# A change to a kernel

A Trainium2 kernel in Tile for eight cores. Each change is traced through the code before it is run; then its result is given, and at the end why.

## The inputs

From the reference program:

~~~python
kernel_name = 'mk_adaln_ffn_d1_seqx_r4_4d2ea3'
~~~

The reference program's inputs, by name, type and shape, before any split over the cores:

~~~text
x: bfloat16 [8, 256, 512]
cond_2048: bfloat16 [8, 512]
L0_cond_W_emb: bfloat16 [512, 1024]
L0_cond_b_emb: bfloat16 [1024]
L0_cond_g_norm: bfloat16 [512]
L0_cond_W_qkv: bfloat16 [512, 1536]
L0_cond_g_q: bfloat16 [32]
L0_cond_g_k: bfloat16 [32]
L0_cond_W_out: bfloat16 [512, 512]
L0_ffn_w1: bfloat16 [1408, 512]
L0_ffn_w2: bfloat16 [512, 1408]
L0_ffn_w3: bfloat16 [1408, 512]
~~~

## The kernel

This version passes the check below.

~~~python
from concourse import mybir
from concourse.kernels.custom_comms.operand import get_peer_info
from concourse.libnrt import ArmIdentity
BF16 = mybir.dt.bfloat16
F16 = mybir.dt.float16
F32 = mybir.dt.float32
ALU = mybir.AluOpType
ACT = mybir.ActivationFunctionType
AX = mybir.AxisListType
ENG = mybir.EngineType
CORES = ("core_a", "core_b", "hbm")
GROUPS = [list(range(8))]
MAGIC = 1536.0
NW = 1408 * 512
PIECES = [(0, slice(0, 512)), (1, slice(0, 256)), (1, slice(256, 512))]
def input_shard_spec():
    return {
        "x": (CORES, None, None),
        "cond_2048": (CORES, None),
        "L0_ffn_w1": (CORES, None),
        "L0_ffn_w2": (CORES, None),
        "L0_ffn_w3": (CORES, None),
    }
def kernel(tc, ins, outs):
    nc = tc.nc
    x_d, cond_d = ins["x"], ins["cond_2048"]
    wemb_d, bemb_d, gn_d = ins["L0_cond_W_emb"], ins["L0_cond_b_emb"], ins["L0_cond_g_norm"]
    wqkv_d, gq_d, gk_d, wout_d = ins["L0_cond_W_qkv"], ins["L0_cond_g_q"], ins["L0_cond_g_k"], ins["L0_cond_W_out"]
    w1_d, w2_d, w3_d = ins["L0_ffn_w1"], ins["L0_ffn_w2"], ins["L0_ffn_w3"]
    out = outs[0]
    logical_pa = {a.logical: a.pa for a in (ArmIdentity(k, n=128) for k in range(128))}
    with tc.sbuf_pool(name="c", bufs=1) as cp, \
            tc.sbuf_pool(name="wk", bufs=2) as wk, \
            tc.psum_pool(name="pq", bufs=2) as pq, \
            tc.psum_pool(name="ps", bufs=2) as ps, \
            tc.psum_pool(name="pt", bufs=2) as pt, \
            tc.manual_schedule(engines={ENG.PE, ENG.Activation, ENG.DVE}):
        cvec = cp.tile([4, 128], BF16, name="cvec")
        nc.scalar.dma_start(out=cvec[:], in_=cond_d[0].rearrange("(a b) -> a b", b=128))
        x_sb = cp.tile([128, 2, 512], BF16, name="x_sb")
        nc.sync.dma_start(out=x_sb[:], in_=x_d[0].rearrange("(t p) d -> p t d", p=128))
        gvec = cp.tile([12, 128], BF16, name="gvec")
        nc.scalar.dma_start(out=gvec[0:4, :], in_=gn_d[:].rearrange("(a b) -> a b", b=128))
        nc.scalar.dma_start(out=gvec[4:12, :], in_=bemb_d[:].rearrange("(a b) -> a b", b=128))
        wemb = cp.tile([128, 4, 1024], BF16, name="wemb")
        we_r = wemb_d[:, :].rearrange("(b p) c -> p b c", p=128)
        for i in range(2):
            nc.sync.dma_start(out=wemb[:, :, i * 512:(i + 1) * 512], in_=we_r[:, :, i * 512:(i + 1) * 512])
        wqkv = cp.tile([128, 4, 1536], BF16, name="wqkv")
        wq_r = wqkv_d[:, :].rearrange("(b p) c -> p b c", p=128)
        def load_qk(h):
            for c in range(2):
                cs = slice(c * 512 + h * 256, c * 512 + h * 256 + 256)
                nc.sync.dma_start(out=wqkv[:, :, cs], in_=wq_r[:, :, cs])
        load_qk(0)
        w13s = cp.tile([88, 2, 2, 512], BF16, name="w13s")
        w2s = cp.tile([64, 1408], BF16, name="w2s")
        nc.sync.dma_start(out=w13s[:, 0], in_=w1_d[:, :].rearrange("(i p) d -> p i d", p=88))
        nc.sync.dma_start(out=w13s[:, 1], in_=w3_d[:, :].rearrange("(i p) d -> p i d", p=88))
        nc.sync.dma_start(out=w2s[:], in_=w2_d[:, :])
        load_qk(1)
        nc.sync.dma_start(out=wqkv[:, :, 1024:1536], in_=wq_r[:, :, 1024:1536])
        wout = cp.tile([128, 4, 512], BF16, name="wout")
        nc.sync.dma_start(out=wout[:], in_=wout_d[:, :].rearrange("(b p) c -> p b c", p=128))
        warm = cp.tile([128, 512], BF16, name="warm")
        nc.vector.memset(warm[:], 0.0)
        onesb = cp.tile([128, 128], BF16, name="onesb")
        nc.vector.memset(onesb[:], 1.0)
        ident = cp.tile([128, 128], BF16, name="ident")
        nc.gpsimd.affine_select(out=ident[:], in_=onesb[:], pattern=[[-1, 128]], compare_op=ALU.is_equal,
                                fill=0.0, base=0, channel_multiplier=1)
        qvec = cp.tile([2, 4, 32], BF16, name="qvec")
        nc.gpsimd.dma_start(out=qvec[0:1], in_=gq_d[None, None, :].broadcast_to([1, 4, 32]))
        nc.gpsimd.dma_start(out=qvec[1:2], in_=gk_d[None, None, :].broadcast_to([1, 4, 32]))
        ones = cp.tile([128, 128], F32, name="ones")
        nc.vector.memset(ones[:], 1.0)
        eps6 = cp.tile([128, 1], F32, name="eps6")
        nc.vector.memset(eps6[:], 1e-6)
        magic = cp.tile([128, 1], F32, name="magic")
        nc.vector.memset(magic[:], MAGIC)
        nmagic = cp.tile([128, 1], F32, name="nmagic")
        nc.vector.memset(nmagic[:], -MAGIC)
        ident16 = cp.tile([128, 128], F16, name="ident16")
        nc.gpsimd.tensor_copy(out=ident16[:], in_=ident[:])
        ind = cp.tile([128, 28], BF16, name="ind")
        nc.vector.memset(ind[:], 0.0)
        e4 = cp.tile([128, 4], BF16, name="e4")
        nc.vector.memset(e4[:], 1.0 / 32)
        e5 = cp.tile([128, 4], BF16, name="e5")
        nc.gpsimd.affine_select(out=e5[:], in_=e4[:], pattern=[[-32, 4]], compare_op=ALU.is_ge,
                                fill=0.0, base=0, channel_multiplier=1)
        nc.gpsimd.affine_select(out=ind[:, 12:16], in_=e5[:], pattern=[[32, 4]], compare_op=ALU.is_ge,
                                fill=0.0, base=31, channel_multiplier=-1)
        ones_big = cp.tile([16, 512], F16, name="ones_big")
        nc.vector.memset(ones_big[:], 1.0)
        bc = cp.tile([16, 4, 4, 32], F16, name="bc")
        nc.gpsimd.affine_select(out=bc[:].rearrange("p a b c -> p (a b) c"),
                                in_=ones_big[:].rearrange("p (a c) -> p a c", c=32),
                                pattern=[[-1, 16], [0, 32]],
                                compare_op=ALU.is_equal, fill=0.0, base=0, channel_multiplier=1)
        sums = cp.tile([128, 4], F32, name="sums")
        nc.vector.memset(sums[:], 0.0)
        v_sb = cp.tile([128, 2, 16, 33], BF16, name="v_sb")
        nc.gpsimd.memset(v_sb[:, :, :, 32:33], 1.0)
        nc.scalar.preload_act_table_set("natural_log_exp_and_others")
        def keep_warm(n, pool=None, tag="s"):
            w_ps = (pool or ps).tile([128, 512], F32, name="w_ps", tag=tag)
            for _ in range(n):
                nc.tensor.matmul(w_ps[:], lhsT=warm[:, 0:128], rhs=warm[:], start=True, stop=True)
        keep_warm(8)
        ssq = cp.tile([128, 2], F32, name="ssq")
        xr = cp.tile([128, 2, 512], BF16, name="xr")
        xrs = cp.tile([128, 2], F32, name="xrs")
        xln = cp.tile([128, 2], F32, name="xln")
        for t in range(2):
            junk = wk.tile([128, 512], BF16, name="junk", tag="junk")
            nc.scalar.activation(out=junk[:], in_=x_sb[:, t, :], func=ACT.Square, accum_out=ssq[:, t:t + 1])
        nc.scalar.activation(out=xln[:], in_=ssq[:], func=ACT.Ln, scale=1.0 / 512, bias=eps6[:])
        nc.scalar.activation(out=xrs[:], in_=xln[:], func=ACT.Exp, scale=-0.5)
        c_ps = pt.tile([128, 4], BF16, name="c_ps", tag="t")
        nc.tensor.transpose(c_ps[:], cvec[:], ident[0:4, 0:4])
        keep_warm(4)
        cond_b = cp.tile([128, 4], BF16, name="cond_b")
        nc.vector.tensor_copy(out=cond_b[:], in_=c_ps[:])
        xTa_ps = pt.tile([128, 3, 2, 128], BF16, name="xTa_ps", tag="t")
        xTb_ps = pt.tile([128, 2, 128], BF16, name="xTb_ps", tag="t")
        xT_ps = [xTa_ps[:, 0], xTa_ps[:, 1], xTa_ps[:, 2], xTb_ps[:]]
        xnT = cp.tile([128, 4, 256], BF16, name="xnT")
        for t in range(2):
            nc.vector.tensor_scalar(out=xr[:, t, :], in0=x_sb[:, t, :], scalar1=xrs[:, t:t + 1], scalar2=None,
                                    op0=ALU.mult)
            for b in range(4):
                nc.tensor.transpose(xT_ps[b][:, t, :], xr[:, t, b * 128:(b + 1) * 128], ident[:])
        ss_ps = pq.tile([128, 8], F32, name="ss_ps", tag="q")
        for c in range(8):
            for b in range(4):
                nc.tensor.matmul(ss_ps[:, c:c + 1], lhsT=wemb[:, b, c * 128:(c + 1) * 128],
                                 rhs=cond_b[:, b:b + 1], start=b == 0, stop=b == 3)
        g_ps = pq.tile([128, 12], BF16, name="g_ps", tag="q")
        nc.tensor.transpose(g_ps[:], gvec[:], ident[0:12, 0:12])
        gb = cp.tile([128, 12], F32, name="gb")
        nc.vector.tensor_copy(out=gb[:], in_=g_ps[:])
        ss = cp.tile([128, 8], F32, name="ss")
        nc.vector.tensor_tensor(out=ss[:], in0=ss_ps[:], in1=gb[:, 4:12], op=ALU.add)
        a_sc = cp.tile([128, 4], F32, name="a_sc")
        nc.vector.scalar_tensor_tensor(out=a_sc[:], in0=ss[:, 0:4], scalar=1.0, in1=gb[:, 0:4],
                                       op0=ALU.add, op1=ALU.mult)
        keep_warm(5)
        for b in range(3):
            nc.vector.tensor_scalar(out=xnT[:, b, :], in0=xT_ps[b].rearrange("p t c -> p (t c)"),
                                    scalar1=a_sc[:, b:b + 1], scalar2=ss[:, 4 + b:5 + b],
                                    op0=ALU.mult, op1=ALU.add)
        nc.scalar.activation(out=xnT[:, 3, :], in_=xT_ps[3].rearrange("p t c -> p (t c)"), func=ACT.Identity,
                             scale=a_sc[:, 3:4], bias=ss[:, 7:8])
        def abs_sum(eng, src, col):
            p, n = src.shape
            if eng is nc.scalar:
                junk2 = wk.tile([128, 1024], BF16, name="junk2", tag="junk2")
                nc.scalar.activation(out=junk2[0:p, 0:n], in_=src, func=ACT.Abs, accum_out=sums[0:p, col:col + 1])
            else:
                nc.vector.tensor_reduce(out=sums[0:p, col:col + 1], in_=src, axis=AX.X, op=ALU.add,
                                        apply_absolute_value=True)
        qk_ps, qk_sb, qkn_sb, rms, rstds, pTs, sq_sb, bc_pss = {}, {}, {}, {}, {}, {}, {}, {}
        o_tok = cp.tile([128, 2, 512], BF16, name="o_tok")
        oT = cp.tile([128, 4, 256], BF16, name="oT")
        def proj(g, h):
            if h == 0:
                qk_ps[g] = pq.tile([128, 512], F32, name="qk_ps", tag="q")
            for b in range(4):
                nc.tensor.matmul(qk_ps[g][:, h * 256:(h + 1) * 256],
                                 lhsT=wqkv[:, b, h * 512 + g * 128:h * 512 + (g + 1) * 128],
                                 rhs=xnT[:, b, :], start=b == 0, stop=b == 3)
        def evac(g, eng):
            qk_sb[g] = cp.tile([128, 512], BF16, name=f"qk_sb{g}")
            if eng is nc.scalar:
                nc.scalar.copy(out=qk_sb[g][:], in_=qk_ps[g][:])
            else:
                nc.vector.tensor_copy(out=qk_sb[g][:], in_=qk_ps[g][:])
        def squares(g, eng):
            sq_sb[g] = wk.tile([128, 512], BF16, name="sq", tag="sq")
            eng.tensor_tensor(out=sq_sb[g][:], in0=qk_sb[g][:], in1=qk_sb[g][:], op=ALU.mult)
        def sumsq(g):
            gg = g % 2
            if gg == 0:
                rms[g // 2] = pt.tile([16, 256], F32, name="rms_ps", tag="t")
            for h in range(2):
                o = 12 - 4 * (2 * h + gg)
                nc.tensor.matmul(rms[g // 2][:], lhsT=ind[:, o:o + 16], rhs=sq_sb[g][:, h * 256:(h + 1) * 256],
                                 start=(gg == 0 and h == 0), stop=(gg == 1 and h == 1))
        def rstd_of(half):
            rln = wk.tile([16, 256], F32, name="rln", tag="rln")
            nc.scalar.activation(out=rln[:], in_=rms[half][:], func=ACT.Ln, bias=eps6[0:16, :])
            rstd = cp.tile([16, 256], F16, name=f"rstd{half}")
            nc.scalar.activation(out=rstd[:], in_=rln[:], func=ACT.Exp, scale=-0.5)
            rstds[half] = rstd
        def vproj(t):
            v_ps2 = pq.tile([128, 512], F32, name="v_ps2", tag="q")
            for b in range(4):
                nc.tensor.matmul(v_ps2[:], lhsT=xnT[:, b, t * 128:(t + 1) * 128], rhs=wqkv[:, b, 1024:1536],
                                 start=b == 0, stop=b == 3)
            nc.vector.tensor_copy(out=v_sb[:, t, :, 0:32], in_=v_ps2[:].rearrange("p (h d) -> p h d", d=32))
        def spread(g):
            bc_ps = pq.tile([128, 512], F32, name="bc_ps", tag="q")
            bc_pss[g] = bc_ps
            for h in range(2):
                nc.tensor.matmul(bc_ps[:, h * 256:(h + 1) * 256],
                                 lhsT=bc[:, 2 * h + g % 2].rearrange("p a b -> p (a b)"), rhs=rstds[g // 2][:],
                                 start=True, stop=True)
        def qknorm(g):
            bc_ps = bc_pss[g]
            qkn = cp.tile([128, 512], BF16, name=f"qkn{g}")
            qkn_sb[g] = qkn
            nc.vector.scalar_tensor_tensor(out=qkn[:, 0:256], in0=qk_sb[g][:, 0:256], scalar=gqk[:, 0:1],
                                           in1=bc_ps[:, 0:256], op0=ALU.mult, op1=ALU.mult)
            nc.vector.tensor_tensor(out=qkn[:, 256:512], in0=qk_sb[g][:, 256:512], in1=bc_ps[:, 256:512],
                                    op=ALU.mult)
        def scores(g, pr):
            qkn = qkn_sb[g]
            s_ps = ps.tile([128, 2, 512], F32, name="s_ps", tag="s")
            for kt in range(2):
                for i in range(2):
                    r = 32 * (2 * pr + i)
                    nc.tensor.matmul(s_ps[:, i, kt * 256:(kt + 1) * 256],
                                     lhsT=qkn[r:r + 32, 256 + kt * 128:256 + (kt + 1) * 128],
                                     rhs=qkn[r:r + 32, 0:256], start=True, stop=True)
            pT = wk.tile([128, 2, 512], BF16, name="pT", tag="pT", bufs=4)
            nc.scalar.activation(out=pT[:], in_=s_ps[:], func=ACT.Exp)
            pTs[g, pr] = pT
        o_pss = {}
        def pv(g, pr):
            if pr == 0:
                o_pss[g] = pt.tile([128, 2, 4, 33], F32, name="o_ps", tag="t")
            o_ps = o_pss[g]
            for j in (2 * pr, 2 * pr + 1):
                pT = pTs[g, j // 2]
                for t in range(2):
                    for kt in range(2):
                        nc.tensor.matmul(o_ps[:, t, j, :],
                                         lhsT=pT[:, j % 2, kt * 256 + t * 128:kt * 256 + (t + 1) * 128],
                                         rhs=v_sb[:, kt, 4 * g + j, :], start=kt == 0, stop=kt == 1)
        def normalise(g):
            o_ps = o_pss[g]
            rc = wk.tile([128, 2, 4, 1], F32, name="rc", tag="rc")
            nc.vector.reciprocal(out=rc[:], in_=o_ps[:, :, :, 32:33])
            for t in range(2):
                nc.vector.tensor_tensor(
                    out=o_tok[:, t, g * 128:(g + 1) * 128].rearrange("p (j d) -> p j d", d=32),
                    in0=o_ps[:, t, :, 0:32], in1=rc[:, t].broadcast_to([128, 4, 32]), op=ALU.mult)
        def flip(g):
            oT_ps = pt.tile([128, 256], BF16, name="oT_ps", tag="t")
            for t in range(2):
                nc.tensor.transpose(oT_ps[:, t * 128:(t + 1) * 128], o_tok[:, t, g * 128:(g + 1) * 128], ident[:])
            nc.vector.tensor_copy(out=oT[:, g, :], in_=oT_ps[:])
        pay13 = [cp.tile([128, 2, 4, 88], BF16, name=f"pay13{i}") for i in range(2)]
        pay2 = cp.tile([128, 11, 64], BF16, name="pay2")
        wall13 = [cp.tile([128, 8, 2, 4, 88], BF16, name=f"wall13{i}") for i in range(2)]
        wall2 = cp.tile([128, 8, 11, 64], BF16, name="wall2")
        mean = cp.tile([128, 4], F32, name="mean")
        nmean = cp.tile([128, 4], F32, name="nmean")
        rmean = cp.tile([128, 4], F32, name="rmean")
        mine = cp.tile([128, 4], F32, name="mine")
        every = cp.tile([128, 8, 4], F32, name="every")
        wqs = {}
        def send_sums():
            tot_ps = pt.tile([128, 4], F32, name="tot_ps", tag="t")
            nc.tensor.matmul(tot_ps[:], lhsT=ones[:], rhs=sums[:], start=True, stop=True)
            nc.vector.tensor_copy(out=mine[:, 0:3], in_=tot_ps[:, 0:3])
            nc.vector.tensor_tensor(out=mine[:, 3:4], in0=tot_ps[:, 3:4], in1=mine[:, 2:3], op=ALU.add)
            with tc.collective(replica_groups=GROUPS, shared_outs=[every[:]], sems=1) as cc:
                inc = cc.remote_dma_broadcast_einops(every[:], mine[:], remote_sem=cc.sems[0],
                                                     repeat="R p f -> S p R f")
                cc.wait_inc(cc.sems[0], inc, acquire=[every[:]])
        def means():
            nc.vector.tensor_reduce(out=mean[:], in_=every[:].rearrange("p r f -> p f r"), axis=AX.X, op=ALU.add)
            nc.vector.tensor_scalar(out=mean[:], in0=mean[:], scalar1=1.0 / NW, scalar2=1e-5, op0=ALU.mult,
                                    op1=ALU.max)
            nc.vector.tensor_scalar(out=nmean[:], in0=mean[:], scalar1=-1.0, scalar2=None, op0=ALU.mult)
            nc.vector.reciprocal(out=rmean[:], in_=mean[:])
        def wquant13(i):
            wcl = wk.tile([88, 2, 512], BF16, name="wcl", tag="wcl")
            wq = wk.tile([88, 2, 512], F16, name="wq", tag="wq")
            for w in range(2):
                nc.vector.tensor_scalar(out=wcl[:, w], in0=w13s[:, w, i], scalar1=mean[0:88, w:w + 1],
                                        scalar2=nmean[0:88, w:w + 1], op0=ALU.min, op1=ALU.max)
                nc.gpsimd.tensor_scalar(out=wq[:, w], in0=wcl[:, w], scalar1=rmean[0:88, w:w + 1],
                                        scalar2=MAGIC, op0=ALU.mult, op1=ALU.add)
            wqs[i] = wq
        def wflip13(i, eng):
            wt_ps = pt.tile([128, 2, 4, 88], F16, name="wt_ps", tag="t")
            for w in range(2):
                for b in range(4):
                    nc.tensor.transpose(wt_ps[:, w, b, :], wqs[i][:, w, b * 128:(b + 1) * 128], ident16[0:88, 0:88])
            dst, src = (z[:].rearrange("p w b c -> p (w b c)") for z in (pay13[i], wt_ps))
            if eng is nc.scalar:
                nc.scalar.activation(out=dst, in_=src, func=ACT.Identity, bias=nmagic[:])
            else:
                nc.vector.tensor_scalar(out=dst, in0=src, scalar1=MAGIC, scalar2=None, op0=ALU.subtract)
        def wquant2():
            wcl2 = cp.tile([64, 1408], BF16, name="wcl2")
            wq2 = cp.tile([64, 2, 8, 88], F16, name="wq2")
            nc.vector.tensor_scalar(out=wcl2[:], in0=w2s[:], scalar1=mean[0:64, 3:4], scalar2=nmean[0:64, 3:4],
                                    op0=ALU.min, op1=ALU.max)
            for i in range(2):
                nc.gpsimd.tensor_scalar(out=wq2[:, i], in0=wcl2[:].rearrange("p (r i c) -> p i r c", i=2, c=88)[:, i],
                                        scalar1=rmean[0:64, 3:4], scalar2=MAGIC, op0=ALU.mult, op1=ALU.add)
            wqs[2] = wq2
        def wflip2():
            wt_ps = pt.tile([128, 11, 64], F16, name="wt2_ps", tag="t")
            src = wqs[2][:].rearrange("p i r c -> p (i r c)")
            for j in range(11):
                nc.tensor.transpose(wt_ps[:, j, :], src[:, j * 128:(j + 1) * 128], ident16[0:64, 0:64])
            nc.scalar.activation(out=pay2[:].rearrange("p j c -> p (j c)"),
                                 in_=wt_ps[:].rearrange("p j c -> p (j c)"), func=ACT.Identity, bias=nmagic[:])
        def send_weights():
            with tc.collective(replica_groups=GROUPS, shared_outs=[w[:] for w in (*wall13, wall2)], sems=3) as cc:
                incs = []
                for k, (dst, src) in enumerate(zip((*wall13, wall2), (*pay13, pay2))):
                    d = dst[:].rearrange("p r j c -> p r (j c)") if k == 2 else dst[:].rearrange("p r w b c -> p r (w b c)")
                    s = src[:].rearrange("p j c -> p (j c)") if k == 2 else src[:].rearrange("p w b c -> p (w b c)")
                    incs.append(cc.remote_dma_broadcast_einops(d, s, remote_sem=cc.sems[k],
                                                               repeat="R p f -> S p R f"))
                for k, dst in enumerate((*wall13, wall2)):
                    cc.wait_inc(cc.sems[k], incs[k], acquire=[dst[:]])
        abs_sum(nc.scalar, w13s[:, 0].rearrange("p i d -> p (i d)"), 0)
        abs_sum(nc.vector, w13s[:, 1].rearrange("p i d -> p (i d)"), 1)
        proj(0, 0)
        proj(0, 1)
        evac(0, nc.scalar)
        squares(0, nc.vector)
        proj(1, 0)
        proj(1, 1)
        evac(1, nc.scalar)
        abs_sum(nc.vector, w2s[:, 0:704], 2)
        squares(1, nc.vector)
        abs_sum(nc.scalar, w2s[:, 704:1408], 3)
        sumsq(0)
        proj(2, 0)
        proj(2, 1)
        sumsq(1)
        rstd_of(0)
        evac(2, nc.vector)
        squares(2, nc.gpsimd)
        q_ps = pt.tile([128, 2], BF16, name="q_ps", tag="t")
        nc.tensor.transpose(q_ps[:], qvec[:].rearrange("p a b -> p (a b)"), ident[0:2, 0:2])
        gq_b = cp.tile([128, 2], F32, name="gq_b")
        nc.vector.tensor_copy(out=gq_b[:], in_=q_ps[:])
        gqk = cp.tile([128, 1], F32, name="gqk")
        nc.vector.scalar_tensor_tensor(out=gqk[:], in0=gq_b[:, 0:1], scalar=32 ** -0.5, in1=gq_b[:, 1:2],
                                       op0=ALU.mult, op1=ALU.mult)
        send_sums()
        proj(3, 0)
        proj(3, 1)
        evac(3, nc.scalar)
        squares(3, nc.gpsimd)
        spread(0)
        qknorm(0)
        spread(1)
        scores(0, 0)
        qknorm(1)
        scores(0, 1)
        sumsq(2)
        vproj(0)
        means()
        scores(1, 0)
        sumsq(3)
        rstd_of(1)
        vproj(1)
        wquant13(0)
        scores(1, 1)
        spread(2)
        qknorm(2)
        pv(0, 0)
        pv(0, 1)
        scores(2, 0)
        spread(3)
        qknorm(3)
        normalise(0)
        wflip13(0, nc.scalar)
        wquant13(1)
        scores(2, 1)
        flip(0)
        pv(1, 0)
        pv(1, 1)
        keep_warm(1, pq, "q")
        scores(3, 0)
        normalise(1)
        wflip13(1, nc.vector)
        keep_warm(1, pq, "q")
        scores(3, 1)
        wquant2()
        flip(1)
        pv(2, 0)
        pv(2, 1)
        keep_warm(2, pq, "q")
        normalise(2)
        flip(2)
        pv(3, 0)
        keep_warm(3, pq, "q")
        pv(3, 1)
        wflip2()
        send_weights()
        keep_warm(2, pq, "q")
        normalise(3)
        flip(3)
        fins = [cp.tile([128, cs.stop - cs.start], BF16, name=f"fin{k}") for k, (_, cs) in enumerate(PIECES)]
        st = [dict(), dict()]
        def outproj(t):
            tk = slice(t * 128, (t + 1) * 128)
            y_ps = pq.tile([128, 512], F32, name="y_ps", tag="q")
            for g in range(4):
                nc.tensor.matmul(y_ps[:], lhsT=oT[:, g, tk], rhs=wout[:, g, :], start=g == 0, stop=g == 3)
                if g == 0:
                    for g2 in range(3):
                        nc.tensor.matmul(y_ps[:, g2 * 128:(g2 + 1) * 128], lhsT=oT[:, g2, tk], rhs=ident[:],
                                         start=False, stop=False, skip_group_check=True)
                if g == 2:
                    nc.tensor.matmul(y_ps[:, 384:512], lhsT=oT[:, 3, tk], rhs=ident[:],
                                     start=False, stop=False, skip_group_check=True)
            st[t].update(y=y_ps)
        def yquant(t):
            y_ps = st[t]["y"]
            am = wk.tile([128, 1], F32, name="am", tag="am")
            nc.vector.tensor_reduce(out=am[:], in_=y_ps[:], axis=AX.X, op=ALU.max, apply_absolute_value=True)
            dq = wk.tile([128, 1], F32, name="dq", tag="dq")
            nc.vector.tensor_scalar(out=dq[:], in0=am[:], scalar1=1e-5, scalar2=1.0 / 127, op0=ALU.max, op1=ALU.mult)
            sc = wk.tile([128, 1], F32, name="sc", tag="sc")
            nc.vector.reciprocal(out=sc[:], in_=dq[:])
            yq = wk.tile([128, 512], F16, name="yq", tag="yq")
            nc.scalar.activation(out=yq[:], in_=y_ps[:], func=ACT.Identity, scale=sc[:], bias=magic[:])
            c13 = wk.tile([128, 2], F32, name="c13", tag="c13")
            nc.vector.tensor_scalar(out=c13[:], in0=mean[:, 0:2], scalar1=dq[:], scalar2=None, op0=ALU.mult)
            st[t].update(c13=c13, yq=yq)
        def yflip(t):
            yq = st[t]["yq"]
            yT_ps = pt.tile([128, 4, 128], F16, name="yT_ps", tag="t")
            for b in range(4):
                nc.tensor.transpose(yT_ps[:, b, :], yq[:, b * 128:(b + 1) * 128], ident16[:])
            xq = wk.tile([128, 4, 128], BF16, name="xq", tag="xq")
            nc.vector.tensor_scalar(out=xq[:], in0=yT_ps[:], scalar1=MAGIC, scalar2=127.0,
                                    op0=ALU.subtract, op1=ALU.min)
            hh = wk.tile([128, 1408], F32, name="hh", tag="hh")
            hm = wk.tile([128, 4], F32, name="hm", tag="hm")
            st[t].update(xq=xq, hh=hh, hm=hm)
        def up(t, c):
            s = st[t]
            c13, xq, hh, hm = s["c13"], s["xq"], s["hh"], s["hm"]
            rs = slice(4 * (c % 2), 4 * (c % 2) + 4)
            h_ps = ps.tile([128, 2, 512], F32, name="h_ps", tag="s")
            for w in range(2):
                for b in range(4):
                    nc.tensor.matmul(h_ps[:, w, 0:352].rearrange("p (r c) -> p r c", r=4), lhsT=xq[:, b, :],
                                     rhs=wall13[c // 2][:, rs, w, b, :], start=b == 0, stop=b == 3)
            sg = wk.tile([128, 352], F32, name="sg", tag="sg")
            nc.scalar.activation(out=sg[:], in_=h_ps[:, 0, 0:352], func=ACT.Silu, scale=c13[:, 0:1])
            cs = slice(c * 352, (c + 1) * 352)
            nc.vector.tensor_tensor(out=hh[:, cs], in0=h_ps[:, 1, 0:352], in1=sg[:], op=ALU.mult)
            nc.vector.tensor_reduce(out=hm[:, c:c + 1], in_=hh[:, cs], axis=AX.X, op=ALU.max,
                                    apply_absolute_value=True)
        def hquant(t, split):
            s = st[t]
            c13, hh, hm = s["c13"], s["hh"], s["hm"]
            ha = wk.tile([128, 1], F32, name="ha", tag="ha")
            nc.vector.tensor_reduce(out=ha[:], in_=hm[:], axis=AX.X, op=ALU.max)
            hs = wk.tile([128, 1], F32, name="hs", tag="hs")
            nc.vector.tensor_scalar(out=hs[:], in0=ha[:], scalar1=c13[:, 1:2], scalar2=1e-5, op0=ALU.mult, op1=ALU.max)
            hr = wk.tile([128, 1], F32, name="hr", tag="hr")
            nc.vector.reciprocal(out=hr[:], in_=hs[:])
            hf = wk.tile([128, 1], F32, name="hf", tag="hf")
            nc.vector.tensor_scalar(out=hf[:], in0=hr[:], scalar1=127.0, scalar2=c13[:, 1:2], op0=ALU.mult, op1=ALU.mult)
            hq = wk.tile([128, 1408], F16, name="hq", tag="hq")
            nc.scalar.activation(out=hq[:, split:1408], in_=hh[:, split:1408], func=ACT.Identity, scale=hf[:],
                                 bias=magic[:])
            if split:
                nc.vector.tensor_scalar(out=hq[:, 0:split], in0=hh[:, 0:split], scalar1=hf[:], scalar2=MAGIC,
                                        op0=ALU.mult, op1=ALU.add)
            ho = wk.tile([128, 1], F32, name="ho", tag="ho")
            nc.vector.tensor_scalar(out=ho[:], in0=hs[:], scalar1=1.0 / 127, scalar2=mean[:, 3:4],
                                    op0=ALU.mult, op1=ALU.mult)
            hT = wk.tile([128, 11, 128], BF16, name="hT", tag="hT")
            s.update(hq=hq, ho=ho, hT=hT)
        def hflip(t, lo, hi):
            hq, hT = st[t]["hq"], st[t]["hT"]
            hT_ps = pt.tile([128, 4, 128], F16, name="hT_ps", tag="t")
            for j in range(lo, hi):
                nc.tensor.transpose(hT_ps[:, j - lo, :], hq[:, j * 128:(j + 1) * 128], ident16[:])
            nc.vector.tensor_scalar(out=hT[:, lo:hi, :], in0=hT_ps[:, 0:hi - lo, :], scalar1=MAGIC,
                                    scalar2=127.0, op0=ALU.subtract, op1=ALU.min)
        def down(t, lo, hi, cs=slice(0, 512)):
            if lo == 0:
                st[t]["o2", cs.start] = pq.tile([128, 512], F32, name="o2_ps", tag="q")
            rs = slice(cs.start // 64, cs.stop // 64)
            for j in range(lo, hi):
                nc.tensor.matmul(st[t]["o2", cs.start][:, cs].rearrange("p (r c) -> p r c", c=64),
                                 lhsT=st[t]["hT"][:, j, :], rhs=wall2[:, rs, j, :], start=j == 0, stop=j == 10)
        def finish(k):
            t, cs = PIECES[k]
            nc.vector.scalar_tensor_tensor(out=fins[k][:], in0=st[t]["o2", cs.start][:, cs], scalar=st[t]["ho"][:],
                                           in1=x_sb[:, t, cs], op0=ALU.mult, op1=ALU.add)
        outproj(0)
        yquant(0)
        outproj(1)
        keep_warm(4)
        yflip(0)
        yquant(1)
        up(0, 0)
        yflip(1)
        up(0, 1)
        up(0, 2)
        up(0, 3)
        up(1, 0)
        hquant(0, 704)
        up(1, 1)
        up(1, 2)
        hflip(0, 0, 4)
        hflip(0, 4, 8)
        up(1, 3)
        hflip(0, 8, 11)
        down(0, 0, 11)
        hquant(1, 896)
        finish(0)
        hflip(1, 0, 4)
        hflip(1, 4, 8)
        down(1, 0, 4, PIECES[1][1])
        hflip(1, 8, 11)
        down(1, 4, 11, PIECES[1][1])
        finish(1)
        down(1, 0, 11, PIECES[2][1])
        finish(2)
        gats = [cp.tile([128, 8, cs.stop - cs.start], BF16, name=f"gat{k}") for k, (_, cs) in enumerate(PIECES)]
        with tc.collective(replica_groups=GROUPS, shared_outs=[g[:] for g in gats], sems=len(PIECES)) as cc:
            for arm in tc.SwitchCoreId([ENG.Pool, ENG.SP], n=128):
                rank = arm.logical % 8
                base = arm.logical - rank
                root = logical_pa[base]
                if rank == 0:
                    cc.wait_entry_barrier(synchronizes=[g[:] for g in gats])
                for k, (t, cs) in enumerate(PIECES):
                    if rank:
                        peer = get_peer_info(arm.pa, root)
                        cc.remote_dma(gats[k][:, rank, :], fins[k][:], remote_sem=cc.sems[k], pid=peer.peer_pid,
                                      routing_id=peer.peer_routing_id, dma_engine_mask=peer.peer_dma_mask)
                    else:
                        ot = out[:, t * 128:(t + 1) * 128, cs].rearrange("r p d -> p r d")
                        nc.sync.dma_start(out=ot[:, 0, :], in_=fins[k][:])
                        inc = sum(get_peer_info(logical_pa[base + r], root).peer_dma_mask.bit_count()
                                  for r in range(1, 8))
                        cc.wait_inc(cc.sems[k], inc, acquire=[gats[k][:]])
                        nc.sync.dma_start(out=ot[:, 1:8, :], in_=gats[k][:, 1:8, :])
~~~

## The check

Each version is built for the chip and then run in the instruction-level simulator with its race detector on. The run must end, and the outputs must be finite and agree with the reference within bounds. A version can fail by a data race, a semaphore race, a deadlock, NaN or inf, wrong values, a read of memory that it has not written, or a refusal by the build. The simulator fills memory that was never written with NaN and refuses most reads of bytes that still belong to an earlier tile. Tile gives a tile its slot at its first write; tiles of one tag take their slots in the order in which the code first writes them, while other ready work may be reordered; a deadlock over slots is found when the kernel is built.

## Change 1, to the kernel above

~~~diff
--- before.py
+++ after.py
@@ -1,3 +1,4 @@
+from contextlib import ExitStack
 from concourse import mybir
 from concourse.kernels.custom_comms.operand import get_peer_info
 from concourse.libnrt import ArmIdentity
@@ -12,7 +13,7 @@
 GROUPS = [list(range(8))]
 MAGIC = 1536.0
 NW = 1408 * 512
-PIECES = [(0, slice(0, 512)), (1, slice(0, 256)), (1, slice(256, 512))]
+PIECES = [(0, slice(0, 256)), (0, slice(256, 512)), (1, slice(0, 256)), (1, slice(256, 512))]
 def input_shard_spec():
     return {
         "x": (CORES, None, None),
@@ -29,7 +30,7 @@
     w1_d, w2_d, w3_d = ins["L0_ffn_w1"], ins["L0_ffn_w2"], ins["L0_ffn_w3"]
     out = outs[0]
     logical_pa = {a.logical: a.pa for a in (ArmIdentity(k, n=128) for k in range(128))}
-    with tc.sbuf_pool(name="c", bufs=1) as cp, \
+    with ExitStack() as stack, tc.sbuf_pool(name="c", bufs=1) as cp, \
             tc.sbuf_pool(name="wk", bufs=2) as wk, \
             tc.psum_pool(name="pq", bufs=2) as pq, \
             tc.psum_pool(name="ps", bufs=2) as ps, \
@@ -52,11 +53,11 @@
             for c in range(2):
                 cs = slice(c * 512 + h * 256, c * 512 + h * 256 + 256)
                 nc.sync.dma_start(out=wqkv[:, :, cs], in_=wq_r[:, :, cs])
-        load_qk(0)
         w13s = cp.tile([88, 2, 2, 512], BF16, name="w13s")
         w2s = cp.tile([64, 1408], BF16, name="w2s")
         nc.sync.dma_start(out=w13s[:, 0], in_=w1_d[:, :].rearrange("(i p) d -> p i d", p=88))
         nc.sync.dma_start(out=w13s[:, 1], in_=w3_d[:, :].rearrange("(i p) d -> p i d", p=88))
+        load_qk(0)
         nc.sync.dma_start(out=w2s[:], in_=w2_d[:, :])
         load_qk(1)
         nc.sync.dma_start(out=wqkv[:, :, 1024:1536], in_=wq_r[:, :, 1024:1536])
@@ -145,6 +146,8 @@
         a_sc = cp.tile([128, 4], F32, name="a_sc")
         nc.vector.scalar_tensor_tensor(out=a_sc[:], in0=ss[:, 0:4], scalar=1.0, in1=gb[:, 0:4],
                                        op0=ALU.add, op1=ALU.mult)
+        q_ps = pq.tile([128, 2], BF16, name="q_ps", tag="q")
+        nc.tensor.transpose(q_ps[:], qvec[:].rearrange("p a b -> p (a b)"), ident[0:2, 0:2])
         keep_warm(5)
         for b in range(3):
             nc.vector.tensor_scalar(out=xnT[:, b, :], in0=xT_ps[b].rearrange("p t c -> p (t c)"),
@@ -152,6 +155,11 @@
                                     op0=ALU.mult, op1=ALU.add)
         nc.scalar.activation(out=xnT[:, 3, :], in_=xT_ps[3].rearrange("p t c -> p (t c)"), func=ACT.Identity,
                              scale=a_sc[:, 3:4], bias=ss[:, 7:8])
+        gq_b = cp.tile([128, 2], F32, name="gq_b")
+        nc.vector.tensor_copy(out=gq_b[:], in_=q_ps[:])
+        gqk = cp.tile([128, 1], F32, name="gqk")
+        nc.vector.scalar_tensor_tensor(out=gqk[:], in0=gq_b[:, 0:1], scalar=32 ** -0.5, in1=gq_b[:, 1:2],
+                                       op0=ALU.mult, op1=ALU.mult)
         def abs_sum(eng, src, col):
             p, n = src.shape
             if eng is nc.scalar:
@@ -193,12 +201,14 @@
             rstd = cp.tile([16, 256], F16, name=f"rstd{half}")
             nc.scalar.activation(out=rstd[:], in_=rln[:], func=ACT.Exp, scale=-0.5)
             rstds[half] = rstd
+        v_pss = {}
         def vproj(t):
-            v_ps2 = pq.tile([128, 512], F32, name="v_ps2", tag="q")
+            v_pss[t] = pq.tile([128, 512], F32, name="v_ps2", tag="q")
             for b in range(4):
-                nc.tensor.matmul(v_ps2[:], lhsT=xnT[:, b, t * 128:(t + 1) * 128], rhs=wqkv[:, b, 1024:1536],
+                nc.tensor.matmul(v_pss[t][:], lhsT=xnT[:, b, t * 128:(t + 1) * 128], rhs=wqkv[:, b, 1024:1536],
                                  start=b == 0, stop=b == 3)
-            nc.vector.tensor_copy(out=v_sb[:, t, :, 0:32], in_=v_ps2[:].rearrange("p (h d) -> p h d", d=32))
+        def vevac(t):
+            nc.vector.tensor_copy(out=v_sb[:, t, :, 0:32], in_=v_pss[t][:].rearrange("p (h d) -> p h d", d=32))
         def spread(g):
             bc_ps = pq.tile([128, 512], F32, name="bc_ps", tag="q")
             bc_pss[g] = bc_ps
@@ -214,43 +224,38 @@
                                            in1=bc_ps[:, 0:256], op0=ALU.mult, op1=ALU.mult)
             nc.vector.tensor_tensor(out=qkn[:, 256:512], in0=qk_sb[g][:, 256:512], in1=bc_ps[:, 256:512],
                                     op=ALU.mult)
-        def scores(g, pr):
+        def scores(g, t):
             qkn = qkn_sb[g]
-            s_ps = ps.tile([128, 2, 512], F32, name="s_ps", tag="s")
+            s_ps = ps.tile([128, 2, 2, 2, 128], F32, name="s_ps", tag="s")
             for kt in range(2):
                 for i in range(2):
-                    r = 32 * (2 * pr + i)
-                    nc.tensor.matmul(s_ps[:, i, kt * 256:(kt + 1) * 256],
-                                     lhsT=qkn[r:r + 32, 256 + kt * 128:256 + (kt + 1) * 128],
-                                     rhs=qkn[r:r + 32, 0:256], start=True, stop=True)
-            pT = wk.tile([128, 2, 512], BF16, name="pT", tag="pT", bufs=4)
-            nc.scalar.activation(out=pT[:], in_=s_ps[:], func=ACT.Exp)
-            pTs[g, pr] = pT
-        o_pss = {}
-        def pv(g, pr):
-            if pr == 0:
-                o_pss[g] = pt.tile([128, 2, 4, 33], F32, name="o_ps", tag="t")
-            o_ps = o_pss[g]
-            for j in (2 * pr, 2 * pr + 1):
-                pT = pTs[g, j // 2]
-                for t in range(2):
-                    for kt in range(2):
-                        nc.tensor.matmul(o_ps[:, t, j, :],
-                                         lhsT=pT[:, j % 2, kt * 256 + t * 128:kt * 256 + (t + 1) * 128],
-                                         rhs=v_sb[:, kt, 4 * g + j, :], start=kt == 0, stop=kt == 1)
-        def normalise(g):
-            o_ps = o_pss[g]
-            rc = wk.tile([128, 2, 4, 1], F32, name="rc", tag="rc")
-            nc.vector.reciprocal(out=rc[:], in_=o_ps[:, :, :, 32:33])
-            for t in range(2):
-                nc.vector.tensor_tensor(
-                    out=o_tok[:, t, g * 128:(g + 1) * 128].rearrange("p (j d) -> p j d", d=32),
-                    in0=o_ps[:, t, :, 0:32], in1=rc[:, t].broadcast_to([128, 4, 32]), op=ALU.mult)
-        def flip(g):
-            oT_ps = pt.tile([128, 256], BF16, name="oT_ps", tag="t")
-            for t in range(2):
-                nc.tensor.transpose(oT_ps[:, t * 128:(t + 1) * 128], o_tok[:, t, g * 128:(g + 1) * 128], ident[:])
-            nc.vector.tensor_copy(out=oT[:, g, :], in_=oT_ps[:])
+                    for pr in range(2):
+                        r = 32 * (2 * pr + i)
+                        nc.tensor.matmul(s_ps[:, pr, i, kt, :], lhsT=qkn[r:r + 32, 256 + kt * 128:256 + (kt + 1) * 128],
+                                         rhs=qkn[r:r + 32, t * 128:(t + 1) * 128], start=True, stop=True)
+            pT = wk.tile([128, 4, 2, 128], BF16, name="pT", tag="pT", bufs=4)
+            nc.scalar.activation(out=pT[:].rearrange("p j k q -> p (j k q)"),
+                                 in_=s_ps[:].rearrange("p a b k q -> p (a b k q)"), func=ACT.Exp)
+            pTs[g, t] = pT
+        o_pss, oT_pss = {}, {}
+        def pv(g, t):
+            o_ps = o_pss[g, t] = pt.tile([128, 4, 33], F32, name="o_ps", tag="t")
+            for j in range(4):
+                for kt in range(2):
+                    nc.tensor.matmul(o_ps[:, j, :], lhsT=pTs[g, t][:, j, kt, :], rhs=v_sb[:, kt, 4 * g + j, :],
+                                     start=kt == 0, stop=kt == 1)
+        def normalise(g, t):
+            o_ps = o_pss[g, t]
+            rc = wk.tile([128, 4, 1], F32, name="rc", tag="rc")
+            nc.vector.reciprocal(out=rc[:], in_=o_ps[:, :, 32:33])
+            nc.vector.tensor_tensor(
+                out=o_tok[:, t, g * 128:(g + 1) * 128].rearrange("p (j d) -> p j d", d=32),
+                in0=o_ps[:, :, 0:32], in1=rc[:].broadcast_to([128, 4, 32]), op=ALU.mult)
+        def flip(t, gs):
+            oT_ps = pt.tile([128, 2, 128], BF16, name="oT_ps", tag="t")
+            for k, g in enumerate(gs):
+                nc.tensor.transpose(oT_ps[:, k, :], o_tok[:, t, g * 128:(g + 1) * 128], ident[:])
+            nc.vector.tensor_copy(out=oT[:, gs[0]:gs[-1] + 1, t * 128:(t + 1) * 128], in_=oT_ps[:, 0:len(gs), :])
         pay13 = [cp.tile([128, 2, 4, 88], BF16, name=f"pay13{i}") for i in range(2)]
         pay2 = cp.tile([128, 11, 64], BF16, name="pay2")
         wall13 = [cp.tile([128, 8, 2, 4, 88], BF16, name=f"wall13{i}") for i in range(2)]
@@ -282,7 +287,8 @@
             for w in range(2):
                 nc.vector.tensor_scalar(out=wcl[:, w], in0=w13s[:, w, i], scalar1=mean[0:88, w:w + 1],
                                         scalar2=nmean[0:88, w:w + 1], op0=ALU.min, op1=ALU.max)
-                nc.gpsimd.tensor_scalar(out=wq[:, w], in0=wcl[:, w], scalar1=rmean[0:88, w:w + 1],
+                eng = nc.vector if (i, w) == (0, 0) else nc.gpsimd
+                eng.tensor_scalar(out=wq[:, w], in0=wcl[:, w], scalar1=rmean[0:88, w:w + 1],
                                         scalar2=MAGIC, op0=ALU.mult, op1=ALU.add)
             wqs[i] = wq
         def wflip13(i, eng):
@@ -309,114 +315,30 @@
             src = wqs[2][:].rearrange("p i r c -> p (i r c)")
             for j in range(11):
                 nc.tensor.transpose(wt_ps[:, j, :], src[:, j * 128:(j + 1) * 128], ident16[0:64, 0:64])
-            nc.scalar.activation(out=pay2[:].rearrange("p j c -> p (j c)"),
-                                 in_=wt_ps[:].rearrange("p j c -> p (j c)"), func=ACT.Identity, bias=nmagic[:])
-        def send_weights():
-            with tc.collective(replica_groups=GROUPS, shared_outs=[w[:] for w in (*wall13, wall2)], sems=3) as cc:
-                incs = []
-                for k, (dst, src) in enumerate(zip((*wall13, wall2), (*pay13, pay2))):
-                    d = dst[:].rearrange("p r j c -> p r (j c)") if k == 2 else dst[:].rearrange("p r w b c -> p r (w b c)")
-                    s = src[:].rearrange("p j c -> p (j c)") if k == 2 else src[:].rearrange("p w b c -> p (w b c)")
-                    incs.append(cc.remote_dma_broadcast_einops(d, s, remote_sem=cc.sems[k],
-                                                               repeat="R p f -> S p R f"))
-                for k, dst in enumerate((*wall13, wall2)):
-                    cc.wait_inc(cc.sems[k], incs[k], acquire=[dst[:]])
-        abs_sum(nc.scalar, w13s[:, 0].rearrange("p i d -> p (i d)"), 0)
-        abs_sum(nc.vector, w13s[:, 1].rearrange("p i d -> p (i d)"), 1)
-        proj(0, 0)
-        proj(0, 1)
-        evac(0, nc.scalar)
-        squares(0, nc.vector)
-        proj(1, 0)
-        proj(1, 1)
-        evac(1, nc.scalar)
-        abs_sum(nc.vector, w2s[:, 0:704], 2)
-        squares(1, nc.vector)
-        abs_sum(nc.scalar, w2s[:, 704:1408], 3)
-        sumsq(0)
-        proj(2, 0)
-        proj(2, 1)
-        sumsq(1)
-        rstd_of(0)
-        evac(2, nc.vector)
-        squares(2, nc.gpsimd)
-        q_ps = pt.tile([128, 2], BF16, name="q_ps", tag="t")
-        nc.tensor.transpose(q_ps[:], qvec[:].rearrange("p a b -> p (a b)"), ident[0:2, 0:2])
-        gq_b = cp.tile([128, 2], F32, name="gq_b")
-        nc.vector.tensor_copy(out=gq_b[:], in_=q_ps[:])
-        gqk = cp.tile([128, 1], F32, name="gqk")
-        nc.vector.scalar_tensor_tensor(out=gqk[:], in0=gq_b[:, 0:1], scalar=32 ** -0.5, in1=gq_b[:, 1:2],
-                                       op0=ALU.mult, op1=ALU.mult)
-        send_sums()
-        proj(3, 0)
-        proj(3, 1)
-        evac(3, nc.scalar)
-        squares(3, nc.gpsimd)
-        spread(0)
-        qknorm(0)
-        spread(1)
-        scores(0, 0)
-        qknorm(1)
-        scores(0, 1)
-        sumsq(2)
-        vproj(0)
-        means()
-        scores(1, 0)
-        sumsq(3)
-        rstd_of(1)
-        vproj(1)
-        wquant13(0)
-        scores(1, 1)
-        spread(2)
-        qknorm(2)
-        pv(0, 0)
-        pv(0, 1)
-        scores(2, 0)
-        spread(3)
-        qknorm(3)
-        normalise(0)
-        wflip13(0, nc.scalar)
-        wquant13(1)
-        scores(2, 1)
-        flip(0)
-        pv(1, 0)
-        pv(1, 1)
-        keep_warm(1, pq, "q")
-        scores(3, 0)
-        normalise(1)
-        wflip13(1, nc.vector)
-        keep_warm(1, pq, "q")
-        scores(3, 1)
-        wquant2()
-        flip(1)
-        pv(2, 0)
-        pv(2, 1)
-        keep_warm(2, pq, "q")
-        normalise(2)
-        flip(2)
-        pv(3, 0)
-        keep_warm(3, pq, "q")
-        pv(3, 1)
-        wflip2()
-        send_weights()
-        keep_warm(2, pq, "q")
-        normalise(3)
-        flip(3)
+            nc.vector.tensor_scalar(out=pay2[:].rearrange("p j c -> p (j c)"),
+                                    in0=wt_ps[:].rearrange("p j c -> p (j c)"), scalar1=MAGIC, scalar2=None,
+                                    op0=ALU.subtract)
+        walls = (*wall13, wall2)
+        def send_weight(cc, k):
+            dst, src = walls[k], (*pay13, pay2)[k]
+            pat = "p r j c -> p r (j c)" if k == 2 else "p r w b c -> p r (w b c)"
+            inc = cc.remote_dma_broadcast_einops(dst[:].rearrange(pat), src[:].rearrange(pat.replace(" r", "")),
+                                                 remote_sem=cc.sems[k], repeat="R p f -> S p R f")
+            cc.wait_inc(cc.sems[k], inc, acquire=[dst[:]])
         fins = [cp.tile([128, cs.stop - cs.start], BF16, name=f"fin{k}") for k, (_, cs) in enumerate(PIECES)]
         st = [dict(), dict()]
-        def outproj(t):
+        def outproj(t, g):
             tk = slice(t * 128, (t + 1) * 128)
-            y_ps = pq.tile([128, 512], F32, name="y_ps", tag="q")
-            for g in range(4):
-                nc.tensor.matmul(y_ps[:], lhsT=oT[:, g, tk], rhs=wout[:, g, :], start=g == 0, stop=g == 3)
-                if g == 0:
-                    for g2 in range(3):
-                        nc.tensor.matmul(y_ps[:, g2 * 128:(g2 + 1) * 128], lhsT=oT[:, g2, tk], rhs=ident[:],
-                                         start=False, stop=False, skip_group_check=True)
-                if g == 2:
-                    nc.tensor.matmul(y_ps[:, 384:512], lhsT=oT[:, 3, tk], rhs=ident[:],
-                                     start=False, stop=False, skip_group_check=True)
-            st[t].update(y=y_ps)
+            if g == 0:
+                st[t]["y"] = pq.tile([128, 512], F32, name="y_ps", tag="q")
+            y_ps = st[t]["y"]
+            if g == 3:
+                nc.tensor.matmul(y_ps[:, 384:512], lhsT=oT[:, 3, tk], rhs=ident[:], start=False, stop=False,
+                                 skip_group_check=True)
+            nc.tensor.matmul(y_ps[:], lhsT=oT[:, g, tk], rhs=wout[:, g, :], start=g == 0, stop=g == 3)
+            if g < 3:
+                nc.tensor.matmul(y_ps[:, g * 128:(g + 1) * 128], lhsT=oT[:, g, tk], rhs=ident[:],
+                                 start=False, stop=False, skip_group_check=True)
         def yquant(t):
             y_ps = st[t]["y"]
             am = wk.tile([128, 1], F32, name="am", tag="am")
@@ -426,7 +348,11 @@
             sc = wk.tile([128, 1], F32, name="sc", tag="sc")
             nc.vector.reciprocal(out=sc[:], in_=dq[:])
             yq = wk.tile([128, 512], F16, name="yq", tag="yq")
-            nc.scalar.activation(out=yq[:], in_=y_ps[:], func=ACT.Identity, scale=sc[:], bias=magic[:])
+            if t == 0:
+                nc.vector.tensor_scalar(out=yq[:], in0=y_ps[:], scalar1=sc[:], scalar2=MAGIC, op0=ALU.mult,
+                                        op1=ALU.add)
+            else:
+                nc.scalar.activation(out=yq[:], in_=y_ps[:], func=ACT.Identity, scale=sc[:], bias=magic[:])
             c13 = wk.tile([128, 2], F32, name="c13", tag="c13")
             nc.vector.tensor_scalar(out=c13[:], in0=mean[:, 0:2], scalar1=dq[:], scalar2=None, op0=ALU.mult)
             st[t].update(c13=c13, yq=yq)
@@ -496,17 +422,104 @@
             t, cs = PIECES[k]
             nc.vector.scalar_tensor_tensor(out=fins[k][:], in0=st[t]["o2", cs.start][:, cs], scalar=st[t]["ho"][:],
                                            in1=x_sb[:, t, cs], op0=ALU.mult, op1=ALU.add)
-        outproj(0)
+        abs_sum(nc.scalar, w13s[:, 0].rearrange("p i d -> p (i d)"), 0)
+        abs_sum(nc.vector, w13s[:, 1].rearrange("p i d -> p (i d)"), 1)
+        proj(0, 0)
+        proj(0, 1)
+        evac(0, nc.scalar)
+        squares(0, nc.vector)
+        abs_sum(nc.scalar, w2s[:, 704:1408], 3)
+        proj(1, 0)
+        proj(1, 1)
+        evac(1, nc.scalar)
+        abs_sum(nc.vector, w2s[:, 0:704], 2)
+        squares(1, nc.vector)
+        sumsq(0)
+        proj(2, 0)
+        proj(2, 1)
+        send_sums()
+        sumsq(1)
+        rstd_of(0)
+        evac(2, nc.vector)
+        squares(2, nc.gpsimd)
+        proj(3, 0)
+        proj(3, 1)
+        evac(3, nc.scalar)
+        squares(3, nc.gpsimd)
+        spread(0)
+        qknorm(0)
+        scores(0, 0)
+        spread(1)
+        vproj(0)
+        qknorm(1)
+        cc = stack.enter_context(tc.collective(replica_groups=GROUPS, shared_outs=[w[:] for w in walls], sems=3))
+        means()
+        wquant13(0)
+        sumsq(2)
+        scores(1, 0)
+        vproj(1)
+        sumsq(3)
+        vevac(0)
+        rstd_of(1)
+        vevac(1)
+        scores(0, 1)
+        spread(2)
+        qknorm(2)
+        wflip13(0, nc.vector)
+        send_weight(cc, 0)
+        scores(2, 0)
+        spread(3)
+        qknorm(3)
+        pv(0, 0)
+        normalise(0, 0)
+        scores(3, 0)
+        wquant13(1)
+        pv(1, 0)
+        normalise(1, 0)
+        flip(0, (0, 1))
+        scores(1, 1)
+        pv(2, 0)
+        normalise(2, 0)
+        wflip13(1, nc.vector)
+        send_weight(cc, 1)
+        outproj(0, 0)
+        outproj(0, 1)
+        flip(0, (2,))
+        scores(2, 1)
+        outproj(0, 2)
+        pv(3, 0)
+        normalise(3, 0)
+        flip(0, (3,))
+        outproj(0, 3)
+        scores(3, 1)
+        nc.scalar.preload_act_table_set("silu_and_others")
         yquant(0)
-        outproj(1)
-        keep_warm(4)
+        wquant2()
+        pv(0, 1)
+        normalise(0, 1)
+        keep_warm(2)
         yflip(0)
+        up(0, 0)
+        pv(1, 1)
+        normalise(1, 1)
+        flip(1, (0, 1))
+        pv(2, 1)
+        normalise(2, 1)
+        pv(3, 1)
+        normalise(3, 1)
+        wflip2()
+        send_weight(cc, 2)
+        stack.close()
+        outproj(1, 0)
+        outproj(1, 1)
+        up(0, 1)
+        flip(1, (2, 3))
+        outproj(1, 2)
+        outproj(1, 3)
+        up(0, 2)
         yquant(1)
-        up(0, 0)
+        up(0, 3)
         yflip(1)
-        up(0, 1)
-        up(0, 2)
-        up(0, 3)
         up(1, 0)
         hquant(0, 704)
         up(1, 1)
@@ -515,17 +528,19 @@
         hflip(0, 4, 8)
         up(1, 3)
         hflip(0, 8, 11)
-        down(0, 0, 11)
+        down(0, 0, 11, PIECES[0][1])
         hquant(1, 896)
         finish(0)
+        down(0, 0, 11, PIECES[1][1])
         hflip(1, 0, 4)
         hflip(1, 4, 8)
-        down(1, 0, 4, PIECES[1][1])
+        finish(1)
+        down(1, 0, 4, PIECES[2][1])
         hflip(1, 8, 11)
-        down(1, 4, 11, PIECES[1][1])
-        finish(1)
-        down(1, 0, 11, PIECES[2][1])
+        down(1, 4, 11, PIECES[2][1])
         finish(2)
+        down(1, 0, 11, PIECES[3][1])
+        finish(3)
         gats = [cp.tile([128, 8, cs.stop - cs.start], BF16, name=f"gat{k}") for k, (_, cs) in enumerate(PIECES)]
         with tc.collective(replica_groups=GROUPS, shared_outs=[g[:] for g in gats], sems=len(PIECES)) as cc:
             for arm in tc.SwitchCoreId([ENG.Pool, ENG.SP], n=128):
~~~

### Trace

1. Diff, in order.
- `PIECES` goes from three to four, each 256 columns wide.
- An `ExitStack` is added, and `load_qk(0)` moves behind the w1/w3 loads.
- `q_ps` moves from pt tag "t" to pq tag "q"; `gq_b` and `gqk` move earlier.
- `vproj` splits into `vproj` and `vevac`.
- `scores(g, t)` now covers four heads and one query half, with `s_ps` as [128,2,2,2,128].
- `pv`, `normalise` and `flip` work per `t`.
- One `wquant13` multiply and the `wflip2` evacuation move to DVE.
- The weight collective is held open, with three separate sends.
- `outproj(t, g)` is one step per g; `yquant(0)` quantises on DVE.
- A Silu table preload is added, the schedule is reordered, and `down`/`finish` run over four pieces.

2. Tag "q", two slots. The order of first writes is ss, g, q_ps, qk0, qk1, qk2, qk3, bc0, bc1, v0, v1, bc2, bc3, y0, y1, then four o2 tiles.
- qk1 needs `q_ps` free. Its reader, `nc.vector.tensor_copy(out=gq_b[:], in_=q_ps[:])`, comes before any proj.
- v0 needs bc0, freed by qknorm(0). v1 needs bc1, freed by qknorm(1), which precedes `means()` on DVE.
- bc2 needs v0. `vevac(0)` follows means and wquant13(0) on DVE, and neither waits for a later PE instruction.
- The third o2 needs `finish(0)`, which follows hquant(1). That needs up(1,3), earlier on PE than the third `down`. The fourth needs finish(1), which DVE issues ahead of the last hflip evacuation.
No cycle in this tag.

3. Tag "t", two slots: after `c_ps`, `xTa_ps` and `xTb_ps`, rms0, tot, rms1, wt0, o(0,0), o(1,0), oT, o(2,0), wt1, oT, o(3,0), oT, o(0,1), yT0, o(1,1), oT, o(2,1), o(3,1), wt2, oT, yT1, then the hT tiles.
- tot is written while rms0 is still open, but in the other slot; sumsq(1) then finishes rms0.
- o(1,0) needs wt0, freed by the DVE subtraction before qknorm(3).
- oT for t=1 needs yT0. Its `xq` read precedes up(0,0)'s DVE work.
- wt2 needs o(2,1), freed by normalise(2,1).
Each release stands ahead of the waiting write.

4. `pT` has four slots: (0,0), (1,0), (0,1), (2,0), then (3,0). Does the fifth Exp hang? It needs pv(0,0), which PE issues before `scores(3, 0)`. (1,1) needs pv(1,0), also earlier. Even if (2,1) had to take (0,1)'s slot, PE reaches pv(0,1) without it: s31 needs only Exp(1,1), and the `keep_warm(2)` that would need Exp(2,1) comes after pv(0,1).

5. The open collective. `send_weight(cc, 0)` broadcasts, then waits on `cc.sems[0]`; k=1 and k=2 use their own semaphores, one wait each. up(0,0) reads `wall13[0]` before `stack.close()`. The preceding `cc.wait_inc(..., acquire=[dst[:]])` orders it, and the last collective likewise reads `gats` inside its block. Every core sends k before waiting for k, and pay13[0] depends on no peer's weights, so no ring of waits forms. The builder code for a long-lived collective is not printed.

6. Values.
- `scores` stores (pr, i, kt, q) contiguously, so flattening gives head j = 2pr+i, matching `pTs[g, t][:, j, kt, :]`. 
- `outproj`: g=0 starts the full bank; identity matmuls for g=0,1,2 add at columns 128g, and g=3's at 384:512 before the stopping matmul. All four residual blocks are added once.
- oT ranges: (0,1), (2), (3) for t=0 and (0,1), (2,3) for t=1; each precedes its outproj.
- `yquant(0)` on DVE computes the same sc·y + 1536 into F16.
- wq's w=0 half is DVE, its w=1 half Pool; disjoint regions.
- Four gats hold 4 × 4096 B, the former 16 KiB.

7. The table preload follows the last Exp, and only Silu and Identity follow it. The Trainium skill names several sets but does not list `silu_and_others`; the name cannot be settled here.

8. PSUM banks in `scores`. One tile is 1024 fp32, two banks: the `pr` index picks the bank, since `[2, 2, 128]` fp32 is 2048 B. Row tile is `r = 32 * (2 * pr + i)`, K=32. The run for kt=0:
- i=0: pr=0 gives row 0 into bank 0 columns 0:128; pr=1 gives row 64 into bank 1 columns 0:128.
- i=1: pr=0 gives row 32 into bank 0 columns 256:384; pr=1 gives row 96 into bank 1 columns 256:384.
For kt=1 the same rows return, 128 columns further. So bank 0 takes rows 0 and 32, and bank 1 takes rows 64 and 96.
Before the change `s_ps[:, i, ...]` made i the bank, and within one call each bank saw a single row tile.

9. Does anything order row 0 against row 32? Neighbours alternate banks, but the one matmul between them uses row 64, disjoint from both. The Trainium skill's TensorE page says matmuls on distinct row groups run concurrently, about 4 ns apart, while 128 columns stream for about 53 ns. In-order start and completion does not keep them apart. Its PSUM page says different row tiles may not write one bank at the same time, software must synchronise them, and the measured outcome is a collision at four or more fp32 columns. All outputs span 128 partitions, so all quadrants are shared. Tile gives two TensorE instructions queue order only, insufficient across row tiles. No semaphore stands between these matmuls: within a call all are ready once qknorm(g) is done and the tile has its slot. Disjoint columns do not help, since the conflict is per bank. It recurs in all eight calls, from `scores(0, 0)` on.

10. Weighing. Slots, collective waits and values close. The row-tile sharing of each score bank is left open by every printed line, and is met before the unlisted table name. What remains uncertain is whether the simulator counts row tiles separated by one matmul as overlapping; alternating banks may hide it. The forecast is a PSUM bank conflict between unordered TensorE writes in `scores`.

Verdict before the run: it fails with a data race (chance of passing: 45 in 100).

### Result

The version failed with a data race.

~~~text
concourse.bass_interp.WorkerRaceCondition: Worker process crashed during simulation: 1 (exit code 1), 2 (exit code 1), 3 (exit code 1), 4 (exit code 1), 5 (exit code 1), 6 (exit code 1), 7 (exit code 1), 8 (exit code 1)
Worker 1 raised bass_rust.PsumBankConflict: PSUM bank conflict (core 0): PE WRITE(s_ps_366) and the earlier PE WRITE(s_ps_366) both use PSUM bank 4, partitions 0-31, and nothing orders them: the earlier instruction is PE instruction #199 and engine PE is only synchronized with PE instructions through #197. PSUM collision: two Tensor Engine matmuls from different row tiles (stationary operands at SBUF partitions 0 and 32, tiling mode 32x128) write the same PSUM bank quadrant (partitions 0-127 and 0-127) without ordering. The PE array runs different row tiles of one tiling mode concurrently; on  [cut]
Prior Instruction I-367 :  PE Matmult out=[dt.float32@s_ps_366_set:[[1024, 128], [1, 128]]] in=[dt.bfloat16@qkn0_363_set:[[512, 32], [1, 128]], dt.bfloat16@qkn0_363_set+256:[[512, 32], [1, 128]]] start_tensor_calc=True stop_tensor_calc=True tile_size=(32, 128) tile_position=(0, 0) ldweights=False  layer=timed_kernel
Current Instruction I-369 :  PE Matmult out=[dt.float32@s_ps_366_set+256:[[1024, 128], [1, 128]]] in=[dt.bfloat16@qkn0_363_set+16384:[[512, 32], [1, 128]], dt.bfloat16@qkn0_363_set+16640:[[512, 32], [1, 128]]] start_tensor_calc=True stop_tensor_calc=True tile_size=(32, 128) tile_position=(32, 0) ldweights=False  layer=timed_kernel
Prior Instruction Traceback:
File "kernel.py", line 451, in kernel
scores(0, 0)
File "kernel.py", line 234, in scores
nc.tensor.matmul(s_ps[:, pr, i, kt, :], lhsT=qkn[r:r + 32, 256 + kt * 128:256 + (kt + 1) * 128],
~~~

## Trying a fix

Steps 8 and 9 of the trace found this fault. I-367 is head 0 at kt=0, row tile 0, in columns 0:128 of `s_ps_366`; I-369 is head 1, row tile 32, at offset 256 of bank 4. PE #199 is the earlier write, #197 the last synchronised one. A repair needs one row tile per bank.

~~~diff
--- before.py
+++ after.py
@@ -227,14 +227,15 @@
         def scores(g, t):
             qkn = qkn_sb[g]
-            s_ps = ps.tile([128, 2, 2, 2, 128], F32, name="s_ps", tag="s")
-            for kt in range(2):
-                for i in range(2):
-                    for pr in range(2):
+            pT = wk.tile([128, 4, 2, 128], BF16, name="pT", tag="pT", bufs=6)
+            for pr in range(2):
+                s_ps = ps.tile([128, 2, 512], F32, name="s_ps", tag="s")
+                for kt in range(2):
+                    for i in range(2):
                         r = 32 * (2 * pr + i)
-                        nc.tensor.matmul(s_ps[:, pr, i, kt, :], lhsT=qkn[r:r + 32, 256 + kt * 128:256 + (kt + 1) * 128],
+                        nc.tensor.matmul(s_ps[:, i, kt * 128:(kt + 1) * 128],
+                                         lhsT=qkn[r:r + 32, 256 + kt * 128:256 + (kt + 1) * 128],
                                          rhs=qkn[r:r + 32, t * 128:(t + 1) * 128], start=True, stop=True)
-            pT = wk.tile([128, 4, 2, 128], BF16, name="pT", tag="pT", bufs=4)
-            nc.scalar.activation(out=pT[:].rearrange("p j k q -> p (j k q)"),
-                                 in_=s_ps[:].rearrange("p a b k q -> p (a b k q)"), func=ACT.Exp)
+                nc.scalar.activation(out=pT[:, 2 * pr:2 * pr + 2].rearrange("p j k q -> p j (k q)"),
+                                     in_=s_ps[:, :, 0:256], func=ACT.Exp)
             pTs[g, t] = pT
         o_pss, oT_pss = {}, {}
~~~

Each score bank now holds one head, and a slot's next writer waits for its Exp. PSUM stays at eight banks. Twice as many score tiles make `scores(3, 1)` wait for Exp(2,1); `pT` gets six slots as a margin, for 4 KiB more, about 182 KiB in all. The long-open collective and `silu_and_others` remain untested and weigh most. Chance of passing: 77 in 100.

The patched version passed the check.

The pass bears out that one row tile per bank cures the fault in simulation; the patched version was not run on a chip. "A repair needs one row tile per bank" is too strong: real ordering between the writes would also do. "About 182 KiB" recounts to about 178 KiB, within the usable 208. Each call gives up its single 1024-element Exp for two of 512. The rise to six `pT` slots was not tested alone.

## Why change 1 failed

The rule is in the Trainium skill: row tiles run concurrently, so two of them may not write one bank unordered, even at disjoint columns. A chip is at risk too: the skill measured error 1004 at four or more fp32 columns, and these write 128. The original kernel had `pr` fixed per call and `i` choosing the bank.

The trace in hindsight. The forecast was right, with the right cause. Steps 8 and 9 decided it.

Step 5 is false in "then waits on `cc.sems[0]`": `wait_inc` here only declares a count, and this core's later accesses to `dst` wait for it. Its "depends on no peer's weights" holds for the gathered weights only: `pay13[0]` uses `mean`, which rests on every core's sums, but that exchange comes first and closes no ring. Step 6 is false in "wq's w=0 half is DVE" as a general statement: that holds for i = 0, while for i = 1 both halves are Pool.

The result settles step 10's doubt: the row-64 matmul between the pair does not hide the conflict from the checker. The failing version was built and stopped only in simulation, so the build accepted step 7's name and step 5's unprinted builder code; the patched version then ran through both. Step 10 is unsupported in "is met before the unlisted table name": set names are resolved at compile time, so a refused name would be expected at the build, ahead of the race.

To carry over. When a change re-indexes a PSUM tile filled by matmuls with K below 128, list the row tile (operand start partition) and the 2 KiB bank of each matmul. Two row tiles of one tiling mode in one bank quadrant need real ordering, which queue order, disjoint columns and one matmul in between did not give here.
